# A change to a kernel

A Trainium2 kernel in Tile for eight cores. Each change is traced through the code before it is run; then its result is given, and at the end why.

## The inputs

From the reference program:

~~~python
kernel_name = 'mk_vit_tower_d1_tok_img1024_r4_b16b6e'
~~~

The reference program's inputs, by name, type and shape, before any split over the cores:

~~~text
x: bfloat16 [32, 3, 224, 224]
L0_tok_W: bfloat16 [256, 588]
L0_tok_b: bfloat16 [256]
L0_attn_wq: bfloat16 [256, 256]
L0_attn_wk: bfloat16 [256, 64]
L0_attn_wv: bfloat16 [256, 64]
L0_attn_wo: bfloat16 [256, 256]
L0_ffn_clip_x: bfloat16 [1]
L0_ffn_clip_down: bfloat16 [1]
L0_ffn_w_gate: bfloat16 [704, 256]
L0_ffn_w_up: bfloat16 [704, 256]
L0_ffn_w_down: bfloat16 [256, 704]
~~~

## The kernel

This version passes the check below. Parts that the changes do not touch are left out, as marked.

~~~python
import numpy as np
import concourse.bass as bass
from concourse import mybir
from concourse.libnrt import PhysicalAddress, get_dma_mask_from_physical, logical_to_physical_core_id
BF = mybir.dt.bfloat16
F16 = mybir.dt.float16
F32 = mybir.dt.float32
I16 = mybir.dt.int16
ALU = mybir.AluOpType
ACTF = mybir.ActivationFunctionType
X = mybir.AxisListType.X
POOL = mybir.EngineType.Pool
SP = mybir.EngineType.SP
NB = 4
NI = 704
NIC = 6
def input_shard_spec():
    r = ("core_a", "core_b", "hbm")
    return {
        "x": (r, None, None, None),
        "L0_ffn_w_gate": (r, None),
        "L0_ffn_w_up": (r, None),
        "L0_ffn_w_down": (r, None),
    }
# ... lines 25 to 43 left out
BIAS = {'Ta': 2.0, 'v': -43.0, 'qd0': -51.0, 'lnxn': -20.5, 'lnxn2': -19.5, 'nbxn': -31.0, 'qd1': -37.5, 'fq': 0.0, 'nbxn2': 2.5, 'Tb0': 47.0, 'ex': -22.5, 'nmxn': -5.0, 'an1': -7.5, 'Cb2': -1.5, 'vd': 10.5, 'Cb1': -76.5, 'agxn': -10.5, 'kz0': -55.0, 'fd': -7.0, 'Cb0': 21.5, 'Tc': 14.5, 'bnxn2': 18.5, 'tok': -8.5, 'wo': 9.5, 'bnxn': -1.0, 'kd': 21.5, 'an0': -52.0, 'as': -53.0, 'kz1': 4.0, 'Tb2': 0.5, 'agxn2': 51.5, 'mx': 8.0, 'nmxn2': -66.0, 'q1': 8.5, 'Tb1': -61.5, 'h1': 1.0, 'Cc': 80.5, 'Ca': 85.0, 'hc': -18.5, 'kz2': 26.5, 'kz3': 51.0, 'k': -28.0, 'q0': 2.0, 'sc': -0.5, 'pv': -1.5, 'mix@': -38.5, 'v@3': -90.5, 'bnxn2@3': 133.5, 'lnxn@2': -39.0, 'an1@0': -113.0, 'wo@0': -35.0, 'Ta@3': -36.5, 'Cb2@1': 102.0, 'nmxn@2': -51.5, 'sc@3': 8.0, 'an0@0': 39.5, 'nbxn2@2': -91.5, 'kd@2': -38.5, 'qd0@0': -83.0, 'Cb0@3': -23.5, 'kz1@0': 27.5, 'Cb1@3': -196.0, 'Cc@2': 87.5, 'qd0@1': -69.5, 'qd0@2': -29.5, 'qd0@3': -138.5, 'bnxn@0': -130.5, 'h1@0': 105.0, 'h1@1': 8.5, 'h1@2': -68.5, 'h1@3': 74.5, 'q1@1': -19.5, 'wo@2': -128.5, 'qd1@3': -17.5, 'nbxn2@1': 10.0, 'g1@3': -92.5, 'fq@': -5.5, 'vd@1': 144.5, 'nmxn2@0': -120.5, 'nmxn2@1': 21.0, 'nmxn2@2': -105.0, 'nmxn2@3': -61.5, 'k@0': -65.5, 'kz3@3': -10.0, 'nbxn2@0': 0.0, 'vd@0': 62.5, 'vd@2': 28.5, 'vd@3': -22.0, 'kz0@0': -172.5, 'agxn2@0': 164.5, 'wo@1': 58.0, 'wo@3': 2.5, 'Tb2@1': 8.0, 'mxl@3': -58.5, 'q1@3': 109.5, 'tok@2': -36.0, 'mx@2': -43.0, 'kz2@1': 19.0, 'mx@1': -100.0, 'bnxn@1': -53.0, 'ex@2': -137.5, 'fd@': -92.5, 'nmxn@0': 25.5, 'nmxn@1': 147.0, 'nmxn@3': -32.5, 'wt@': 99.5, 'agxn@1': 59.5, 'bnxn@2': 71.0, 'bnxn@3': -125.0, 'q0@3': 36.0, 'Cc@0': 148.0, 'Cc@1': 194.5, 'Cc@3': 76.5, 'kz3@1': 86.0, 'bnxn2@2': 36.0, 'Ca@0': 62.5, 'Ca@1': 70.0, 'Ca@2': -23.0, 'Ca@3': 132.5, 'lnxn2@0': 6.5, 'Ta@0': 65.0, 'hc@0': -123.0, 'wm@3': -135.0, 'sc@0': -3.0, 'lnxn@0': -58.5, 'as@3': -41.0, 'kz2@0': 2.0, 'Cb2@0': -148.5, 'tok@0': 145.0, 'Tc@0': 10.5, 'agxn2@1': 157.5, 'qd1@0': -131.5, 'lnxn@1': -19.5, 'Tb2@2': 24.0, 'q0@0': -41.0, 'mx@0': -145.0, 'an1@1': 26.5, 'lnxn@3': 2.0, 'an1@3': -111.0, 'ex@1': 32.5, 'sc@1': -5.5, 'bnxn2@0': -63.5, 'bnxn2@1': -76.0, 'kz0@1': -112.5, 'kz0@2': -58.5, 'kz0@3': 16.0, 'Ta@1': 39.5, 'Ta@2': 43.0, 'g3@3': -49.0, 'agxn@2': 5.0, 'hc@3': -81.0, 'kd@0': -2.5, 'qd1@1': -50.5, 'qd1@2': -61.5, 'agxn2@2': -20.0, 'agxn2@3': 69.0, 'kz3@0': 121.5, 'hc@1': -10.5, 'lnxn2@3': -8.0, 'lnxn2@1': -113.0, 'lnxn2@2': 9.5, 'kz1@2': -64.5, 'nbxn@3': -107.5, 'tok@1': -60.5, 'ptf@3': -150.0, 'v@1': -64.5, 'v@0': -132.0, 'v@2': -75.5, 'wrep@': 111.0, 'Tb2@0': 49.5, 'Tb0@3': 63.0, 'nbxn@1': -177.5, 'ex@3': -96.5, 'pv@1': -27.0, 'loc@3': 89.5, 'Tc@2': 100.5, 'Cb2@2': 25.5, 'kd@1': 35.5, 'kz2@2': 43.0, 'q0@1': -1.5, 'q0@2': 30.0, 'as@1': -59.0, 'kz2@3': 125.0, 'Tb1@3': -92.5, 'kz1@3': -6.5, 'g2@3': -59.5, 'an1@2': 93.5, 'wc@': 33.0, 'k@3': -2.5, 'an0@2': 34.5, 'nbxn@2': 23.5, 'pv@3': 6.5, 'an0@1': -162.0, 'hc@2': -100.5, 'an0@3': -42.0, 'Tc@1': 5.5, 'Tc@3': 211.0, 'k@1': -124.5, 'k@2': -22.0, 'ex@0': -24.0, 'kz3@2': 115.0, 'kz1@1': 38.5, 'q1@2': 59.0, 'pv@2': -40.5, 'kd@3': -67.5, 'as@0': -32.0, 'as@2': -87.0, 'q1@0': 8.5, 'sc@2': -4.0, 'agxn@0': 21.5, 'agxn@3': -44.0, 'pv@0': -72.5, 'tok@3': -12.5}
PRIO, FORCE = [55, 198, 54, 286, 259, 199, 51, 203, 251, 288, 86, 82, 83, 52, 86, 41, 94, 102, 234, 58, 100, 37, 42, 261, 260, 261, 85, 210, 309, 93, 109, 166, 308, 161, 107, 227, 306, 97, 324, 88, 325, 110, 287, 285, 204, 205, 281, 257, 250, 53, 59, 60, 252, 251, 36, 39, 283, 252, 192, 38, 289, 241, 187, 40, 57, 56, 61, 62, 194, 302, 186, 301, 87, 146, 185, 299, 91, 165, 162, 249, 85, 150, 147, 180, 101, 168, 82, 316, 164, 179, 80, 231, 151, 217, 111, 237, 172, 177, 98, 134, 153, 179, 111, 141, 219, 220, 280, 197, 118, 228, 245, 314, 67, 64, 303, 305, 27, 304, 293, 114, 282, 218, 284, 193, 298, 251, 235, 102, 101, 300, 240, 236, 160, 264, 169, 83, 171, 263, 78, 148, 113, 77, 82, 258, 315, 152, 178, 145, 180, 112, 138, 233, 183, 76, 133, 232, 182, 89, 124, 143, 155, 84, 188, 68, 319, 142, 173, 79, 119, 123, 184, 83, 121, 139, 154, 89, 159, 122, 224, 74, 120, 225, 244, 292, 66, 196, 30, 69, 115, 70, 28, 95, 19, 21, 16, 279, 33, 192, 189, 163, 149, 240, 309, 242, 309, 312, 262, 307, 321, 230, 310, 156, 323, 190, 221, 140, 175, 229, 226, 243, 220, 135, 176, 158, 207, 90, 131, 117, 223, 81, 130, 116, 167, 75, 127, 128, 206, 91, 136, 219, 31, 129, 297, 99, 211, 132, 296, 92, 294, 195, 209, 73, 213, 126, 216, 91, 212, 17, 20, 295, 22, 268, 18, 29, 15, 14, 11, 48, 32, 96, 3, 248, 47, 200, 170, 144, 137, 317, 181, 311, 320, 320, 174, 247, 322, 125, 253, 157, 313, 294, 71, 291, 318, 90, 65, 222, 63, 290, 254, 214, 49, 80, 269, 212, 208, 72, 268, 267, 255, 106, 269, 215, 50, 105, 191, 24, 25, 267, 256, 108, 278, 269, 239, 104, 202, 269, 238, 99, 279, 270, 277, 44, 103, 201, 34, 26, 273, 13, 246, 4, 272, 276, 8, 5, 35, 9, 6, 45, 43, 1, 2, 7, 265, 266, 0, 275, 46, 271, 10, 12, 274, 23], {20: "PL", 115: "DVE", 119: "DVE", 133: "ACT", 142: "PL", 143: "DVE", 208: "DVE", 218: "PL", 269: "PL", 293: "PL", 298: "ACT", 339: "DVE"}
class Plan:
    LAT, SAME, WIN = 0.2, {"PE": 0.0}, 0.05
    def __init__(self, pools, bias):
        self.ops, self.pools, self.bias, self.image, self.chain = [], dict(pools), bias, "", {}
    def op(self, eng, dur, prio, fn, deps=(), alloc=(), free=(), rel=0.0, tag=""):
        engs = eng if isinstance(eng, dict) else {eng: dur}
        alt = isinstance(eng, dict)
        full = f"{tag}@{self.image}"
        prio += self.bias.get(full, self.bias.get(tag, 0.0))
        n = len(self.ops)
        if PRIO:
            prio = PRIO[n]
        if n in FORCE:
            engs = {FORCE[n]: engs[FORCE[n]]}
        self.ops.append(dict(e=engs, alt=alt, p=prio, fn=fn, deps=sorted(set(deps)), al=list(alloc), fr=list(free), rel=rel, tag=full, i=len(self.ops)))
        return len(self.ops) - 1
# ... lines 62 to 114 left out
    def emit(self):
        for i in self.order():
            o = self.ops[i]
            if o["alt"]:
                o["fn"](self.eng[i])
            else:
                o["fn"]()
def kernel(tc, ins, outs):
# ... lines 123 to 125 left out
    groups = [list(range(8))]
    V, S, G, T = nc.vector, nc.scalar, nc.gpsimd, nc.tensor
# ... lines 128 to 131 left out
    identf_d = nc.inline_tensor(ident_np, name="identf")
    mask_d = nc.inline_tensor(mask_np.astype(ml_dtypes.bfloat16), name="maskb")
    ones_d = nc.inline_tensor(np.ones((1, 14336), dtype=ml_dtypes.bfloat16), name="onesrow")
    with tc.sbuf_pool(name="const", bufs=1) as cp:
        def ct(shape, dt, name):
            return cp.tile(shape, dt, name=name)
        identb = ct([128, 128], BF, "identb_s")
        ident16 = ct([128, 128], F16, "ident16_s")
        identf = ct([128, 128], F32, "identf_s")
# ... lines 141 to 152 left out
        sig = ct([128, 2], F32, "sig")
# ... lines 154 to 175 left out
        mx1 = ct([128, NB], F32, "mx1")
        loc1 = ct([1, 1], F32, "loc1")
        red1 = ct([128, 1], F32, "red1")
        red2 = ct([128, 1], F32, "red2")
# ... lines 180 to 182 left out
        ones1 = ct([1, 128], F32, "ones1")
        osig = ct([1, 2, 128], F32, "osig")
# ... lines 185 to 194 left out
        def load_x(eng, b, q, c):
            eng.dma_start(
                x_s[42 * q + 14 * c:42 * q + 14 * c + 14, b, :, 0:224 - q],
                ins["x"][b, c, :, q:224].rearrange("(g i) w -> i g w", i=14))
# ... lines 199 to 222 left out
        def fallback():
            with tc.psum_pool(name="fb_s", bufs=1) as fs, tc.psum_pool(name="fb_t", bufs=1) as ft, tc.psum_pool(name="fb_o", bufs=1) as fo, \
                    tc.psum_pool(name="fb_m", bufs=1) as fm, tc.sbuf_pool(name="fb_w", bufs=1) as fw:
                mask = fw.tile([128, 768], BF, name="f_mask")
                nc.sync.dma_start(mask[:], mask_d[:])
                with tc.For_i(0, NB) as b:
                    kz = fw.tile([128, 4, 256], F16, name="f_kz")
                    qx = fw.tile([128, 4, 256], F16, name="f_qx")
                    va = fw.tile([128, 2, 4, 17], F16, name="f_va")
                    hb = fw.tile([128, 2, 256], F32, name="f_h")
                    h1b = fw.tile([128, 2, 256], F32, name="f_h1")
# ... lines 234 to 238 left out
                    at = fw.tile([128, 2, 256], F16, name="f_at")
                    with tc.For_i(0, 4) as c:
                        qc = fw.tile([128, 256], F16, name="f_qc")
                        V.tensor_copy(qc[:].unsqueeze(1), qx[:, bass.ds(c, 1)])
                        atc = fw.tile([128, 2, 64], F16, name="f_atc")
                        for st in range(2):
                            po = fo.tile([128, 4, 32], F32, name="f_po")
                            ps = fs.tile([128, 4, 256], F32, name="f_ps")
# ... lines 247 to 249 left out
                            m = fw.tile([128, 4], F32, name="f_m")
                            V.tensor_reduce(m[:], ps[:], X, ALU.max)
                            sh = fw.tile([128, 4, 256], F32, name="f_sh")
                            V.tensor_tensor(sh[:], ps[:], m[:].unsqueeze(2).broadcast_to([128, 4, 256]), ALU.subtract)
                            p = fw.tile([128, 4, 256], BF, name="f_p")
                            S.activation(p[:], sh[:], ACTF.Exp, scale=0.25)
                            pt = ft.tile([128, 4, 256], BF, name="f_pt")
# ... lines 257 to 259 left out
                            pT = fw.tile([128, 4, 256], BF, name="f_pT")
# ... lines 261 to 264 left out
                            rc = fw.tile([128, 4], F32, name="f_rc")
# ... lines 266 to 268 left out
                    def transposed(src, dst):
                        pt = ft.tile([128, 2, 256], F16, name="f_pt")
                        for t in range(2):
                            for k in range(2):
                                T.transpose(pt[:, k, 128 * t:128 * t + 128], src[:, t, 128 * k:128 * k + 128], ident16[:])
                        V.tensor_copy(dst, pt[:])
                    aT = fw.tile([128, 2, 256], F16, name="f_aT")
                    transposed(at, aT[:])
                    xn = fw.tile([128, 2, 256], F16, name="f_xn")
                    for t in range(2):
                        pw = fm.tile([128, 256], F32, name="f_pw")
# ... lines 280 to 283 left out
                        st6 = fw.tile([128, 6], F32, name="f_st")
                        mv = fw.tile([128, 2], F32, name="f_mv")
                        rs = fw.tile([128, 1], F32, name="f_rs")
# ... lines 287 to 289 left out
                        S.activation(rs[:], rs[:], ACTF.Exp, scale=-0.5)
                        V.tensor_scalar(xn[:, t, :], h1, mv[:, 0:1], rs[:], ALU.subtract, ALU.mult)
                    V.tensor_copy(h1_s[:, one], h1b[:].unsqueeze(1))
                    V.tensor_reduce(mx1[:, one], xn[:].rearrange("p t d -> p (t d)"), X, ALU.max, apply_absolute_value=True)
                    x2b = fw.tile([128, 2, 256], F16, name="f_x2")
                    transposed(xn, x2b[:])
                    V.tensor_copy(x2T[:, :, bass.ds(256 * b, 256)], x2b[:])
                V.tensor_reduce(red1[:], mx1[:], X, ALU.max)
                ptf = fm.tile([1, 128], F32, name="f_pf")
                T.transpose(ptf[:], red1[:], identf[:])
                locf = fw.tile([1, 1], F32, name="f_loc")
                V.tensor_reduce(locf[:], ptf[:], X, ALU.max)
                G.tensor_copy(loc1[:], locf[:])
        ENG = {mybir.EngineType.PE, mybir.EngineType.Activation, mybir.EngineType.DVE, POOL}
# ... lines 304 to 308 left out
        with pm_ as pm, pS_ as pS, pO_ as pO, wp_ as wp, pp_ as pp_pool, tc.manual_schedule(engines=ENG):
            PE, ACT, DVE, PL = "PE", "ACT", "DVE", "PL"
            P = Plan({"ps": 2, "po": 1, "mm": 3, "pp": 4}, BIAS)
            def copy_on(e, dst, src):
                (S.copy if e == ACT else V.tensor_copy)(dst, src)
            fill0 = G.to_reg(0.0)
            dmy = pO.tile([128, 512], F32, name="po")
            def warm(n):
                for _ in range(n):
                    T.matmul(dmy[:], wz[:, 0:128], wz[:], start=True, stop=True)
            warm(8)
            TG = ((0, 2), (2, 4), (4, 6), (6, 7))
            wrep = P.op(DVE, 0.37, -101, lambda: V.tensor_copy(wt_n[:, :, 588:1175], wt_n[:, :, 1:588]), rel=12.4, tag="wrep")
            wpt, wTx, o = {}, [], wrep
            for grp, (n0, n1) in enumerate(TG):
                def f(grp=grp, n0=n0, n1=n1):
                    wpt[grp] = (pS, pS, pm, pO)[grp].tile([128, 2, 256], BF, name=("ps", "ps", "mm", "po")[grp])
                    for n in range(n0, n1):
                        for ec in range(2):
                            s_ = wt_n[:, ec].rearrange("p (m s) -> p m s", s=14)[:, :, 2 * n]
                            T.transpose(wpt[grp][0:85, n - n0, 128 * ec:128 * ec + 128], s_, identb[:])
# ... lines 330 to 333 left out
            def warm_more():
                wm = pS.tile([128, 2, 512], F32, name="ps")
                for _ in range(5):
                    T.matmul(wm[:, 0, :], wz[:, 0:128], wz[:], start=True, stop=True)
            P.op(PE, 1.07, -99, warm_more, deps=[o], alloc=[("ps", "wm0")], free=["wm0"], tag="wm0")
            wq5 = wq_n[:].rearrange("p c (h t d) -> p c h t d", h=16, t=2)
            wx5 = wqx[:].rearrange("p c (h u t d) -> p c h u t d", h=16, u=2, t=2)
            wk5 = wkv_n[:, :, 0:64].rearrange("p c (h t d) -> p c h t d", h=4, t=2)
            wkx6 = wkx[:].rearrange("p c n (h u t d) -> p c n h u t d", h=4, u=2, t=2)
            def f():
                for c in range(2):
                    G.tensor_copy(wx5[:, c, :, 0], wq5[:, c])
                    G.tensor_copy(wx5[:, c, :, 1, 1], wq5[:, c, :, 0])
                    G.tensor_copy(wx5[:, c, :, 1, 0], wq5[:, c, :, 1])
            wqo = P.op(PL, 1.7, -90, f, rel=16.6)
            def f():
                G.memset(eps[:], 1e-5)
                G.memset(kzs[0][:].bitcast(mybir.dt.uint32), 0)
                for va in vas:
                    G.memset(va[:, :, :, 16:17], 1.0)
            P.op(PL, 1.0, -91, f)
            def f():
                G.memset(ones1[:], 1.0)
                G.memset(onesc[:], 1.0)
                G.memset(mhalf[:], -0.5)
                G.memset(dq[:, 640:704], 0.0)
                G.memset(wsc[:, :, 5:6], 0.0)
                G.memset(hr[0:64, 5, :], 0.0)
                for kz in kzs[1:]:
                    G.memset(kz[:].bitcast(mybir.dt.uint32), 0)
            P.op(PL, 2.0, -80, f, rel=15.0)
            def f():
                for c in range(2):
                    for u in range(2):
                        V.tensor_copy(wkx6[:, c, 0, :, u], wk5[:, c])
                        V.tensor_copy(wkx6[:, c, 1, :, u, 1], wk5[:, c, :, 0])
                        V.tensor_copy(wkx6[:, c, 1, :, u, 0], wk5[:, c, :, 1])
            wko = P.op(DVE, 1.0, -90, f, rel=17.0)
            def absmax(dst2, src, n):
                for i, sg in enumerate((1.0, -1.0)):
                    V.tensor_scalar(junk[:, 0:n], src, sg, -3.0e38, ALU.mult, ALU.max, accum_out=dst2[:, i:i + 1])
            D = [dict() for _ in range(NB)]
            def tile_ops(b):
                d = D[b]
                def new(key, shape, dt, pool=None, name=None):
                    d[key] = (pool or wp).tile(shape, dt, name=name or key)
                    return d[key]
                return d, new
            def ln_ops(b, pr, src, dstkey, dep, deps_src, eng):
                d, new = tile_ops(b)
                def st():
                    st_ = new("st" + dstkey, [128, 2, 6], F32)
                    new("mv" + dstkey, [128, 2, 2], F32)
                os_ = []
                for t in range(2):
                    def f(t=t):
                        if "st" + dstkey not in d:
                            st()
                        V.bn_stats(d["st" + dstkey][:, t, :], src[:, t, :])
                    os_.append(P.op(DVE, 0.34, pr + 0.01 * t, f, deps=deps_src[t], tag="bn" + dstkey))
                def f():
                    for t in range(2):
                        V.bn_aggr(d["mv" + dstkey][:, t, :], d["st" + dstkey][:, t, :])
# ... lines 397 to 403 left out
                    def f(e):
                        rs = new("rs" + dstkey, [128, 2], F32)
                        if e == ACT:
                            S.activation(rs[:], d["mv" + dstkey][:, :, 1], ACTF.Ln, bias=eps[:])
                            S.activation(rs[:], rs[:], ACTF.Exp, scale=-0.5)
                        else:
                            G.tensor_scalar(rs[:], d["mv" + dstkey][:, :, 1], 1e-5, None, ALU.add)
                            G.tensor_tensor(rs[:], rs[:], mhalf[:], ALU.pow)
# ... lines 412 to 414 left out
                    def f(e=DVE, t=t):
                        if dstkey not in d:
                            new(dstkey, [128, 2, 256], F16)
                        rs, mv, dst = d["rs" + dstkey], d["mv" + dstkey], d[dstkey]
                        (G if e == PL else V).tensor_scalar(dst[:, t, :], src[:, t, :], mv[:, t, 0:1], rs[:, t:t + 1], ALU.subtract, ALU.mult)
                    outs_.append(P.op({DVE: 0.33} if fixed else {DVE: 0.33, PL: 1.19}, 0, pr + 0.6, f, deps=[o] + (outs_ if fixed else []), tag="nm" + dstkey))
                return outs_
            def transpose_ops(b, pr, srckey, dst_fn, deps, tag):
                d, new = tile_ops(b)
                def f():
                    pt = new("pt" + tag, [128, 2, 256], F16, pool=pm, name="mm")
                    src = d[srckey]
                    for t in range(2):
                        for k in range(2):
                            T.transpose(pt[:, k, 128 * t:128 * t + 128], src[:, t, 128 * k:128 * k + 128], ident16[:])
                o = P.op(PE, 0.27, pr, f, deps=deps, alloc=[("mm", ("pt", tag, b))], tag="T" + tag)
                return P.op({ACT: 0.48} if tag == "c" and b == NB - 1 else {DVE: 0.33, ACT: 0.48}, 0, pr, lambda e: copy_on(e, dst_fn(), d["pt" + tag][:]), deps=[o], free=[("pt", tag, b)], tag="C" + tag)
            XREL = (15.4, 20.0, 23.5, 26.8)
            def pre_ops(b, pr):
                d, new = tile_ops(b)
                o = None
                for n, (j0, j1) in enumerate(TG):
                    def f(j0=j0, j1=j1, n=n):
                        if n == 0:
                            d["ph"] = [pm.tile([128, 512], F32, name="mm") for _ in range(2)]
                        for m in range(j0, j1):
                            K = 85 if m == 6 else 84
                            for hf in range(2):
                                lhsT = x_s[0:K, b, 8 * hf:8 * hf + 8, :].rearrange("p g (x j) -> p g x j", j=14)[:, :, :, 2 * m]
                                T.matmul(d["ph"][hf][:, 0:256], lhsT, wT[0:K, m, :], start=(m == 0), stop=(m == 6))
                    o = P.op(PE, 0.266 * (j1 - j0), pr, f, deps=[wTx[n]] + ([] if o is None else [o]), rel=XREL[b],
                             alloc=[("mm", ("ph", b, 0)), ("mm", ("ph", b, 1))] if n == 0 else [], tag="tok")
                if b == 0:
                    def f():
                        wm = pS.tile([128, 2, 512], F32, name="ps")
                        for _ in range(8):
                            T.matmul(wm[:, 0, :], wz[:, 0:128], wz[:], start=True, stop=True)
# ... lines 452 to 458 left out
                for cc in range(2):
                    def f(cc=cc):
                        pq = new(f"pq{cc}", [128, 512], F32, pool=pm, name="mm")
                        for u in range(2):
                            for k in range(2):
                                T.matmul(pq[:, 256 * u:256 * u + 256], wqx[:, k, 128 * (2 * cc + u):128 * (2 * cc + u) + 128], d["xT"][:, k, :], start=(k == 0), stop=(k == 1))
                    o = P.op(PE, 0.53, pr + 3 + cc, f, deps=[xT, wqo], alloc=[("mm", ("q", b, cc))], tag=f"q{cc}")
                    def f(cc=cc):
                        if cc == 0:
                            d["qx"] = qxs[b]
                        V.tensor_tensor(d["qx"][:, 2 * cc:2 * cc + 2, :], d[f"pq{cc}"][:].rearrange("p (u s) -> p u s", u=2), tab[:, 0:256].unsqueeze(1).broadcast_to([128, 2, 256]), ALU.mult)
# ... lines 470 to 474 left out
                def f():
                    pk = new("pk", [128, 512], F32, pool=pm, name="mm")
                    for u in range(2):
                        for k in range(2):
                            T.matmul(pk[:, 256 * u:256 * u + 256], wkx[:, k, u, :], d["xT"][:, k, :], start=(k == 0), stop=(k == 1))
# ... lines 480 to 483 left out
                    def f(e=DVE, j=j):
                        r = slice(32 * j, 32 * j + 32)
                        (G if e == PL else V).tensor_tensor(kzs[b][r, j, :], d["ktmp"][r, 0:256], d["ktmp"][r, 256:512], ALU.add)
                    kd.append(P.op({DVE: 0.2} if b == 0 else {DVE: 0.2, PL: 0.62}, 0, pr + 2.95, f, deps=[o], tag=f"kz{j}"))
                def f():
                    pv = new("pv", [128, 512], F32, pool=pm, name="mm")
                    for t in range(2):
                        for k in range(2):
                            T.matmul(pv[:, 64 * t:64 * t + 64], d["xT"][:, k, 128 * t:128 * t + 128], wkv_n[:, k, 64:128], start=(k == 0), stop=(k == 1))
# ... lines 493 to 495 left out
            def mask_on_pe(it):
                return False
            def attn_ops(b, qd, kd, vd, pr):
                d, new = tile_ops(b)
                an = []
                for it in range(8):
# ... lines 502 to 504 left out
                    def f(it=it, c=c, jp=jp, onpe=onpe):
                        ps = new(f"ps{it}", [128, 2, 512], F32, pool=pS, name="ps")
                        for u in range(2):
                            kz, qx = kzs[b], d["qx"]
                            j = 2 * jp + u
                            if onpe:
                                T.matmul(ps[:, u, 0:256], identb[:], mask[:, 0:256], start=True, stop=False, skip_group_check=True)
                            o0 = ps[:, u, 0:512].rearrange("p (a s) -> p a s", a=2)[:, :, 0:128]
                            T.matmul(o0, kz[:, j, 0:128], qx[:, c, :], start=not onpe, stop=True, skip_group_check=True)
                            T.matmul(ps[:, u, 128:256], kz[:, j, 128:256], qx[:, c, 128:256], start=not onpe, stop=True, skip_group_check=True)
                    o = P.op(PE, 0.68 if onpe else 0.40, pr + it - 1, f, deps=[qd[c // 2], kd[2 * jp], kd[2 * jp + 1]] + P.chain.get("sc", []), alloc=[("ps", ("s", b, it))], tag="sc")
                    P.chain["sc"] = [o]
                    if b == NB - 1 and it == 7:
                        def f():
                            wm = pm.tile([128, 512], F32, name="mm")
                            for _ in range(5):
                                T.matmul(wm[:], wz[:, 0:128], wz[:], start=True, stop=True)
# ... lines 522 to 525 left out
                        def f(it=it):
                            diag = d[f"pp{it}"][:, :, 0:256].rearrange("p u (a s) -> p u a s", a=2)
                            G.affine_select(diag, diag, pattern=[[0, 2], [0, 2], [1, 128]], compare_op=ALU.is_ge, fill=fill0, base=0, channel_multiplier=-1)
                        o = P.op(PL, 0.6, pr + it - 1, f, deps=[o], tag="as")
                    def f(it=it, hh=hh, ccc=ccc, jp=jp):
                        if it % 4 == 0:
                            new(f"po{hh}", [128, 2, 8, 17], F32, pool=pO, name="po")
                        pp, va, po = d[f"pp{it}"], vas[b], d[f"po{hh}"]
                        for u in range(2):
                            j = 2 * jp + u
                            hl = 4 * ccc + j
                            T.matmul(po[:, 0, hl, :], pp[:, u, 0:128], va[:, 0, j, :], start=True, stop=True, skip_group_check=True)
                            T.matmul(po[:, 1, hl, :], pp[:, u, 256:384], va[:, 0, j, :], start=True, stop=False, skip_group_check=True)
                            T.matmul(po[:, 1, hl, :], pp[:, u, 128:256], va[:, 1, j, :], start=False, stop=True, skip_group_check=True)
# ... lines 540 to 542 left out
                        def f(hh=hh):
                            if "at" not in d:
                                new("at", [128, 2, 256], F16)
                            V.tensor_tensor(d["at"][:].rearrange("p t (x h d) -> p t x h d", x=2, h=8)[:, :, hh], d[f"po{hh}"][:, :, :, 0:16], recs[:, b, hh].unsqueeze(3).broadcast_to([128, 2, 8, 16]), ALU.mult)
# ... lines 547 to 549 left out
            def post_ops(b, an, pr):
# ... lines 551 to 553 left out
                for hh in ((0, 1) if last else (2,)):
                    ks = (0, 1) if hh == 2 else (hh,)
                    def f(hh=hh, ks=ks):
                        pt = new(f"ptb{hh}", [128, 2, 256], F16, pool=pm, name="mm")
                        for t in range(2):
                            for k in ks:
                                T.transpose(pt[:, k, 128 * t:128 * t + 128], d["at"][:, t, 128 * k:128 * k + 128], ident16[:])
                    o = P.op(PE, 0.13 * len(ks), pr + (-2.5 if hh == 0 else 0), f, deps=an if hh == 2 else an[hh:hh + 1], alloc=[("mm", ("b", hh, b))], tag=f"Tb{hh}")
                    def f(e, hh=hh, ks=ks):
                        if "aT" not in d:
                            new("aT", [128, 2, 256], F16)
                        copy_on(e, d["aT"][:, ks[0]:ks[-1] + 1, :], d[f"ptb{hh}"][:, ks[0]:ks[-1] + 1, :])
                    aT.append(P.op({DVE: 0.2 if last else 0.33, ACT: 0.27 if last else 0.48}, 0, pr + (-2.5 if hh == 0 else 0), f, deps=[o], free=[("b", hh, b)], tag=f"Cb{hh}"))
                def f():
                    pw_ = new("pw", [128, 512], F32, pool=pm, name="mm")
                    for t in range(2):
                        for k in range(2):
                            T.matmul(pw_[:, 256 * t:256 * t + 256], d["aT"][:, k, 128 * t:128 * t + 128], wo_s[:, k, :], start=(k == 0), stop=(k == 1))
                o = P.op(PE, 0.53, pr + 1, f, deps=aT, alloc=[("mm", ("w", b))], tag="wo")
                if last:
                    def f():
                        d["wm"] = pm.tile([128, 512], F32, name="mm")
                        for _ in range(6):
                            T.matmul(d["wm"][:], wz[:, 0:128], wz[:], start=True, stop=True)
                    P.op(PE, 1.3, pr + 1.5, f, deps=[o], alloc=[("mm", "wm")], free=["wm"], tag="wm")
                hs = []
                for t in range(2):
                    hs.append(P.op(DVE, 0.34, pr + 1 + 0.01 * t, lambda t=t: V.tensor_tensor(h1_s[:, b, t, :], d["pw"][:, 256 * t:256 * t + 256], h_s[:, b, t, :], ALU.add), deps=[o] + hs, free=[("w", b)] if t == 1 else [], tag="h1"))
                nrm = ln_ops(b, pr + 2, h1_s[:, b], "xn2", None, [[hs[0]], [hs[1]]], DVE if last else ACT)
                def f():
                    V.tensor_reduce(mx1[:, b:b + 1], d["xn2"][:].rearrange("p t d -> p (t d)"), X, ALU.max, apply_absolute_value=True)
                    if last:
                        V.tensor_reduce(red1[:], mx1[:], X, ALU.max)
                o = P.op(DVE, 0.75 if last else 0.6, pr + (2.8 if last else 4), f, deps=nrm, tag="mxl" if last else "mx")
                if last:
                    def f():
                        d["ptf"] = pm.tile([1, 128], F32, name="mm")
                        T.transpose(d["ptf"][:], red1[:], identf[:])
                    o = P.op(PE, 0.12, pr + 2.9, f, deps=[o], alloc=[("mm", "ptf")], tag="ptf")
                    def f():
                        wm = pm.tile([128, 512], F32, name="mm")
                        for _ in range(3):
                            T.matmul(wm[:], wz[:, 0:128], wz[:], start=True, stop=True)
                    P.op(PE, 0.1, pr + 2.9, f, deps=[o], alloc=[("mm", "wm4")], free=["wm4"], tag="wm4")
                    P.op(DVE, 0.2, pr + 2.9, lambda: V.tensor_reduce(loc1[:], d["ptf"][:], X, ALU.max), deps=[o], free=["ptf"], tag="loc")
                tc_ = transpose_ops(b, pr + 3, "xn2", lambda: x2T[:, :, 256 * b:256 * b + 256], nrm, "c")
                if last:
                    def f():
                        wm = pm.tile([128, 512], F32, name="mm")
                        for _ in range(6):
                            T.matmul(wm[:], wz[:, 0:128], wz[:], start=True, stop=True)
                    P.op(PE, 1.3, pr + 2.7, f, deps=[tc_ - 1], alloc=[("mm", "wm2")], free=["wm2"], tag="wm2")
            def chain(eng, steps, prio, tag):
                o = None
                for n, (dur, fn) in enumerate(steps):
                    o = P.op(dur if isinstance(dur, dict) else eng, dur, prio, fn, deps=[] if o is None else [o], rel=WR, tag=f"{tag}{n}")
                return o
            def fw_q():
                return chain(DVE, [
                    (0.6, lambda: V.tensor_reduce(am[:], gu_l[:], X, ALU.max, apply_absolute_value=True)),
                    (0.08, lambda: V.tensor_scalar(asc[:], am[:], 1.0 / 127.0, None, ALU.mult)),
                    (0.08, lambda: V.reciprocal(iw[:], asc[:])),
                    (0.2, lambda: V.tensor_scalar(gu16[:, 0, :], gu_l[:, 0, :], iw[:, 0:1], None, ALU.mult)),
                    (0.2, lambda: V.tensor_scalar(gu16[:, 1, :], gu_l[:, 1, :], iw[:, 1:2], None, ALU.mult)),
                    ({DVE: 0.2, ACT: 0.56, PL: 0.36}, lambda e: (S.copy if e == ACT else G.tensor_copy if e == PL else V.tensor_copy)(guq[:], gu16[:]))], 8, "fq")
            def fd_q():
                return chain(DVE, [
                    (0.8, lambda: V.tensor_reduce(amd[:, 0:1], d_l[:], X, ALU.max, apply_absolute_value=True)),
                    (0.07, lambda: V.tensor_scalar(amd[:, 1:2], amd[:, 0:1], 1.0 / 127.0, None, ALU.mult)),
                    (0.08, lambda: V.reciprocal(amd[:, 2:3], amd[:, 1:2])),
                    (0.32, lambda: V.tensor_scalar(d16[:], d_l[:], amd[:, 2:3], None, ALU.mult)),
                    ({DVE: 0.3, ACT: 0.68}, lambda e: S.activation(dq[:, 0:640], d16[:, 0:640], ACTF.Copy, scale=amd[:, 1:2]) if e == ACT else V.tensor_scalar(dq[:, 0:640], d16[:, 0:640], amd[:, 1:2], None, ALU.mult)),
                    ({DVE: 0.15, PL: 0.37}, lambda e: (G if e == PL else V).tensor_scalar(dq[:, 704:768], d16[:, 640:704], amd[:, 1:2], None, ALU.mult))], 10, "fd")
            fwd = {}
            def fw_t():
                pt = fwd["pt"] = pm.tile([128, 4, 88], BF, name="mm")
                for k in range(2):
                    for kk in range(2):
                        T.transpose(pt[:, 2 * k + kk, :], guq[:, k, 128 * kk:128 * kk + 128], identb[0:88, 0:88])
            def fr_t():
                pr = fwd["pr"] = pm.tile([1, 2, 88], F32, name="mm")
                for k in range(2):
                    T.transpose(pr[0:1, k, :], asc[:, k:k + 1], identf[0:88, 0:88])
            def fd_t():
                pt = pm.tile([128, 6, 32], BF, name="mm")
                for c in range(NIC):
                    T.transpose(pt[:, c, :], dq[:, 128 * c:128 * c + 128], identb[0:32, 0:32])
                fwd["pd"] = pt
            gat = {}
            def f_send():
                cm = tc.collective(replica_groups=groups, shared_outs=[wguT[:], wdT[:], wscr[:]], sems=1)
                cc = cm.__enter__()
                (recv,) = cc.sems
                inc = 0
                inc += cc.remote_dma_broadcast_einops(wguT[:].rearrange("p q (r f) -> p q r f", r=8), gT_l[:], remote_sem=recv, repeat="R p q f -> S p q R f")
                inc += cc.remote_dma_broadcast_einops(wdT[:], dT_l[:], remote_sem=recv, repeat="R p f -> S p R f")
                inc += cc.remote_dma_broadcast_einops(wscr[:].rearrange("p k (r f) -> p k r f", r=8), scr_l[:], remote_sem=recv, repeat="R p k f -> S p k R f")
                gat["v"] = (cm, cc, recv, inc)
            def f_recv():
                cm, cc, recv, inc = gat["v"]
                cc.wait_inc(recv, inc, acquire=[wguT[:], wdT[:], wscr[:]])
                cm.__exit__(None, None, None)
            def f_scale():
                for k in range(2):
                    for c in range(NIC):
                        p0, n = (0, 128) if c < 5 else (64 * k, 64)
                        nc.sync.dma_start(wsc[p0:p0 + n, k, c:c + 1], wscr[:, k, 128 * c:128 * c + n].rearrange("o (p f) -> o p f", f=1))
            def sigma():
                S.activation(sig[:], clip[:], ACTF.Exp, scale=-1.0)
            def osig_():
                for k in range(2):
                    G.tensor_scalar(osig[:, k, :], ones1[:], sig[0:1, k:k + 1], None, ALU.mult)
            WR = 21.5
            def f_loads():
                for k, nm in enumerate(["L0_ffn_w_gate", "L0_ffn_w_up"]):
                    nc.gpsimd.dma_start(gu_l[:, k, :], ins[nm][:, :])
                nc.gpsimd.dma_start(d_l[:], ins["L0_ffn_w_down"][:, :])
                nc.gpsimd.dma_start(identf[:], identf_d[:])
            P.op(PL, 1.8, -85, f_loads, deps=[wqo], tag="fl")
            fq = fw_q()
            dqo = fd_q()
            sg = P.op(ACT, 0.1, 12, sigma, rel=30.0)
            sg = P.op(DVE, 0.08, 12, lambda: V.tensor_scalar(sig[:], sig[:], 1.0, 127.0, ALU.add, ALU.mult), deps=[sg], tag="sg1")
            sg = P.op(DVE, 0.08, 12, lambda: V.reciprocal(sig[:], sig[:]), deps=[sg], tag="sg2")
            P.op(PL, 0.8, 30, osig_, deps=[sg], tag="sg3")
            o = P.op(PE, 0.3, 12, fw_t, deps=[fq], alloc=[("mm", "fw")])
            e1 = P.op({DVE: 0.45, ACT: 0.4}, 0, 12, lambda e: copy_on(e, gT_l[:], fwd["pt"][:]), deps=[o], free=["fw"])
            o = P.op(PE, 0.3, 13, fr_t, deps=[fq], alloc=[("mm", "fr")])
            e2 = P.op(DVE, 0.25, 13, lambda: V.tensor_copy(scr_l[:], fwd["pr"][:]), deps=[o], free=["fr"])
            o = P.op(PE, 0.3, 13, fd_t, deps=[dqo], alloc=[("mm", "fd")])
            e3 = P.op(DVE, 0.2, 13, lambda: V.tensor_copy(dT_l[:], fwd["pd"][:].rearrange("p c e -> p (c e)")), deps=[o], free=["fd"])
            snd = P.op(PL, 0.6, 14, f_send, deps=[e1, e2, e3])
            net = P.op("NET", 4.5, 0, lambda: None, deps=[snd], tag="net")
            rcv = P.op(PL, 0.2, 22, f_recv, deps=[net])
            P.op("SP", 9.0, 24, f_scale, deps=[rcv])
            def f_mix():
                for k in range(2):
                    for w in range(2):
                        G.tensor_copy(wmix[:, k, 64 * w:64 * w + 64], wguT[:, 2 * w + k, 640:704])
# ... lines 693 to 698 left out
            def guard1():
                rv = recs[:].rearrange("p b x t h -> p (b x t h)")
                V.scalar_tensor_tensor(gsel[:], rv, 1e30, gsel[:], ALU.is_lt, ALU.mult, accum_out=gcnt[:])
            def guard2():
                gat["g"] = pm.tile([1, 1], F32, name="mm")
                T.matmul(gat["g"][:], gcnt[:], onesc[:], start=True, stop=True)
            o = P.op(DVE, 0.14, 8 * NB + 9.5, lambda: V.tensor_scalar(gsel[:], recs[:].rearrange("p b x t h -> p (b x t h)"), 1e-30, None, ALU.is_gt), deps=an, tag="g0")
            o = P.op(DVE, 0.2, 8 * NB + 9.5, guard1, deps=[o], tag="g1")
            o = P.op(PE, 0.1, 8 * NB + 9.5, guard2, deps=[o], alloc=[("mm", "g")], tag="g2")
            P.op(DVE, 0.06, 8 * NB + 9.5, lambda: V.tensor_copy(gflag[:], gat["g"][:]), deps=[o], free=["g"], tag="g3")
            P.emit()
            good = nc.values_load(gflag[0:1, 0:1], min_val=0, max_val=32 * NB * 128)
        with tc.If(good < 32 * NB * 128):
            fallback()
        ENG2 = {mybir.EngineType.PE, mybir.EngineType.Activation, mybir.EngineType.DVE, POOL}
        def global_max(mx, which, nm, wp, pO, warm):
            if which == 0:
                loc = loc1
            else:
                V.tensor_reduce(red2[:], mx, X, ALU.max)
                ptf = pO.tile([1, 128], F32, name="po")
                T.transpose(ptf[:], red2[:], identf[:])
                loc = cp.tile([1, 1], F32, name="loc" + nm)
                V.tensor_reduce(loc[:], ptf[:], X, ALU.max)
            warm(0)
            every = cp.tile([1, 8, 1], F32, name="every" + nm)
            with tc.collective(replica_groups=groups, shared_outs=[every[:]], sems=1) as cc:
                (recv,) = cc.sems
                inc = cc.remote_dma_broadcast_einops(every[:], loc[:], remote_sem=recv, repeat="R p f -> S p R f")
                cc.wait_inc(recv, inc, acquire=[every[:]])
            pb = pO.tile([128, 8], F32, name="po")
            T.matmul(pb[:], osig[:, which, :], every[:].rearrange("p r f -> p (r f)"), start=True, stop=True)
            s_ = cp.tile([128, 1], F32, name="s" + nm)
            inv = cp.tile([128, 1], F32, name="inv" + nm)
            V.tensor_reduce(s_[:], pb[:], X, ALU.max)
            V.reciprocal(inv[:], s_[:])
            warm(1)
            return s_, inv
        hq = cp.tile([128, NIC, 1024], BF, name="hq")
        mx2 = cp.tile([128, 8], F32, name="mx2")
        sc1 = cp.tile([128, 2, NIC], F32, name="sc1")
        with tc.psum_pool(name="ps_x", bufs=2) as pO, tc.sbuf_pool(name="workx", bufs=2) as wp, tc.manual_schedule(engines=ENG2):
            dm = pO.tile([128, 512], F32, name="dm")
            def warm1(n):
                for _ in range((0, 3)[n]):
                    T.matmul(dm[:], wz[:, 0:128], wz[:], start=True, stop=True)
            S.activation(wp.tile([128, 1], F32, name="tl")[:], red1[:], ACTF.Silu)
            s1, inv1 = global_max(mx1[:], 0, "1", wp, pO, warm1)
            q16 = x_s[:, 0].rearrange("p g f -> p (g f)")[:, 0:2048].bitcast(I16).rearrange("p (a f) -> p a f", a=4)
            def q_to16(tq, k):
                V.tensor_scalar(q16[:, 2 * tq + k, :], x2T[:, k, 512 * tq:512 * tq + 512], inv1[:], 127.0, ALU.mult, ALU.min)
            def q_clip(tq, k):
                V.tensor_scalar(x2q[:, k, 512 * tq:512 * tq + 512], q16[:, 2 * tq + k, :], -128.0, 127.0, ALU.max, ALU.min)
            S.activation(q16[:, 2, :], x2T[:, 0, 512:1024], ACTF.Copy, scale=inv1[:])
            q_to16(0, 0)
# ... lines 754 to 760 left out
        with tc.psum_pool(name="ps_g", bufs=2) as pg, tc.psum_pool(name="ps_u", bufs=2) as pu, tc.sbuf_pool(name="work2", bufs=2) as w2, tc.manual_schedule(engines=ENG2):
            def gu_mm(ps, w, c, tqs):
                for tq in tqs:
                    sl = slice(512 * tq, 512 * tq + 512)
                    for k in range(2):
                        T.matmul(ps[:, sl], wguT[:, w + k, 128 * c:128 * c + 128], x2q[:, k, sl], start=(k == 0), stop=(k == 1))
            def act(c, g_, sil, sl):
                S.activation(sil[:, sl], g_[:, sl], ACTF.Silu, scale=sc1[:, 0, c:c + 1])
            def mul(c, u_, sil, sl):
                V.scalar_tensor_tensor(hr[:, c, sl], u_[:, sl], sc1[:, 1, c:c + 1], sil[:, sl], ALU.mult, ALU.mult)
            def act_abs(c):
                ab = w2.tile([128, 1024], BF, name="ab")
                S.activation(ab[:], hr[:, c, :], ACTF.Abs)
                return ab
            def pmax(ab, col):
                V.tensor_scalar(junk[:], ab[:], 1.0, -3.0e38, ALU.mult, ALU.max, accum_out=mx2[:, col:col + 1])
            def tiles():
                return (pg.tile([128, 1024], F32, name="g_"), pu.tile([128, 1024], F32, name="u_"), w2.tile([128, 1024], BF, name="sil"))
            half = [slice(0, 512), slice(512, 1024)]
            full = slice(0, 1024)
            sil = w2.tile([128, 1024], BF, name="sil")
            for hf in range(2):
                gu = (pg, pu)[hf].tile([128, 512], F32, name=("g_", "u_")[hf])
# ... lines 784 to 797 left out
            for hf in range(2):
                g_ = pg.tile([128, 512], F32, name="g_")
                u_ = pu.tile([128, 512], F32, name="u_")
                sil = w2.tile([128, 512], BF, name="sil")
# ... lines 802 to 810 left out
            ab = w2.tile([128, 512], BF, name="ab")
            S.activation(ab[:], hr[:, 4, half[0]], ACTF.Abs)
            dm = pg.tile([128, 512], F32, name="g_")
# ... lines 814 to 817 left out
        with tc.psum_pool(name="ps_o2", bufs=1) as pO, tc.psum_pool(name="ps_d", bufs=5) as pd, tc.sbuf_pool(name="work3", bufs=3) as wp:
            ev = [cp.tile([128, 8, 256], BF, name=f"everyo{u}") for u in range(8)]
            o_s = [cp.tile([128, 256], BF, name=f"o_s{u}") for u in range(8)]
            with tc.manual_schedule(engines=ENG2):
                dm = pO.tile([128, 512], F32, name="dm")
                def warm2(n):
                    for _ in range((2, 1)[n]):
                        T.matmul(dm[:], wz[:, 0:128], wz[:], start=True, stop=True)
                s2, inv2 = global_max(mx2[:, 0:7], 1, "2", wp, pO, warm2)
                def quant(u):
                    q16 = wp.tile([128, NIC, 128], I16, name="q16b")
                    sl = slice(128 * u, 128 * u + 128)
                    V.tensor_scalar(q16[:], hr[:, :, sl], inv2[:], 127.0, ALU.mult, ALU.min)
                    V.tensor_scalar(hq[:, :, sl], q16[:], -128.0, None, ALU.max)
                def down(u):
                    pdt = pd.tile([128, 256], F32, name="pdt")
                    for c in range(NIC):
                        T.matmul(pdt[:], hq[:, c, 128 * u:128 * u + 128], wdT[:, :, 32 * c:32 * c + 32], start=(c == 0), stop=(c == NIC - 1))
                    return pdt
                def fin(u, pdt):
                    b, t = divmod(u, 2)
                    V.scalar_tensor_tensor(o_s[u][:], pdt[:], s2[:], h1_s[:, b, t, :], ALU.mult, ALU.add)
# ... lines 840 to 848 left out
            with tc.collective(replica_groups=groups, shared_outs=[e[:] for e in ev], sems=len(pieces), stream="gather") as cc:
                for arm in tc.SwitchCoreId([POOL, SP], n=128):
# ... lines 851 to 854 left out
                    if r == 0:
                        cc.wait_entry_barrier(synchronizes=[e[:] for e in ev])
                        tot = 0
                        for rr in range(1, 8):
                            s_ = logical_to_physical_core_id(base + rr, arm.node_id_4, trn_type="TRN2")
                            tot += bin(get_dma_mask_from_physical(s_, dphys)).count("1")
                        def own(u):
                            nc.sync.dma_start(oview[u // 2, u % 2][:, 0], o_s[u][:])
                        own(0)
                        own(1)
                        for n, (u, p0, p1) in enumerate(pieces):
                            cc.wait_inc(cc.sems[n], tot, acquire=[ev[u][p0:p1]])
                            nc.sync.dma_start(oview[u // 2, u % 2][p0:p1, 1:8], ev[u][p0:p1, 1:8, :])
                            if 0 < u < 7:
# ... lines 869 to 874 left out
~~~

## The check

Each version is built for the chip and then run in the instruction-level simulator with its race detector on. The run must end, and the outputs must be finite and agree with the reference within bounds. A version can fail by a data race, a semaphore race, a deadlock, NaN or inf, wrong values, a read of memory that it has not written, or a refusal by the build. The simulator fills memory that was never written with NaN and refuses most reads of bytes that still belong to an earlier tile. Tile gives a tile its slot at its first write; tiles of one tag take their slots in the order in which the code first writes them, while other ready work may be reordered; a deadlock over slots is found when the kernel is built.

## Change 1, to the kernel above

~~~diff
--- before.py
+++ after.py
@@ -174,14 +174,16 @@
         x2T = ct([128, 2, 1024], F16, "x2T")
         x2q = ct([128, 2, 1024], BF, "x2q")
         mx1 = ct([128, NB], F32, "mx1")
-        loc1 = ct([1, 1], F32, "loc1")
-        red1 = ct([128, 1], F32, "red1")
-        red2 = ct([128, 1], F32, "red2")
+        loc1 = ct([128, 1], F32, "loc1")
+        tr1 = ct([128, 32], F32, "tr1")
+        red1 = tr1[:, 0:1]
+        trT = ct([128, 32], F32, "trT")
+        red2 = tr1[:, 0:1]
         junk = ct([128, 1024], BF, "junk")
         junk2 = ct([128, 512], BF, "junk2")
         recs = ct([128, NB, 2, 2, 8], F32, "recs")
-        ones1 = ct([1, 128], F32, "ones1")
-        osig = ct([1, 2, 128], F32, "osig")
+        ones1 = ct([128, 128], F32, "ones1")
+        osig = ct([128, 2, 128], F32, "osig")
         wz = ct([128, 512], BF, "wz")
         onesc = ct([128, 1], F32, "onesc")
         mhalf = ct([128, 2], F32, "mhalf")
@@ -295,11 +297,8 @@
                     transposed(xn, x2b[:])
                     V.tensor_copy(x2T[:, :, bass.ds(256 * b, 256)], x2b[:])
                 V.tensor_reduce(red1[:], mx1[:], X, ALU.max)
-                ptf = fm.tile([1, 128], F32, name="f_pf")
-                T.transpose(ptf[:], red1[:], identf[:])
-                locf = fw.tile([1, 1], F32, name="f_loc")
-                V.tensor_reduce(locf[:], ptf[:], X, ALU.max)
-                G.tensor_copy(loc1[:], locf[:])
+                V.transpose(trT[:], tr1[:])
+                V.tensor_reduce(loc1[:], trT[:], X, ALU.max)
         ENG = {mybir.EngineType.PE, mybir.EngineType.Activation, mybir.EngineType.DVE, POOL}
         pm_ = tc.psum_pool(name="ps_mm", bufs=3)
         pS_ = tc.psum_pool(name="ps_s", bufs=2)
@@ -354,6 +353,7 @@
             P.op(PL, 1.0, -91, f)
             def f():
                 G.memset(ones1[:], 1.0)
+                G.memset(tr1[:], 0.0)
                 G.memset(onesc[:], 1.0)
                 G.memset(mhalf[:], -0.5)
                 G.memset(dq[:, 640:704], 0.0)
@@ -586,16 +586,13 @@
                         V.tensor_reduce(red1[:], mx1[:], X, ALU.max)
                 o = P.op(DVE, 0.75 if last else 0.6, pr + (2.8 if last else 4), f, deps=nrm, tag="mxl" if last else "mx")
                 if last:
-                    def f():
-                        d["ptf"] = pm.tile([1, 128], F32, name="mm")
-                        T.transpose(d["ptf"][:], red1[:], identf[:])
-                    o = P.op(PE, 0.12, pr + 2.9, f, deps=[o], alloc=[("mm", "ptf")], tag="ptf")
+                    o = P.op(DVE, 0.12, pr + 2.9, lambda: V.transpose(trT[:], tr1[:]), deps=[o], tag="ptf")
                     def f():
                         wm = pm.tile([128, 512], F32, name="mm")
                         for _ in range(3):
                             T.matmul(wm[:], wz[:, 0:128], wz[:], start=True, stop=True)
                     P.op(PE, 0.1, pr + 2.9, f, deps=[o], alloc=[("mm", "wm4")], free=["wm4"], tag="wm4")
-                    P.op(DVE, 0.2, pr + 2.9, lambda: V.tensor_reduce(loc1[:], d["ptf"][:], X, ALU.max), deps=[o], free=["ptf"], tag="loc")
+                    P.op(DVE, 0.2, pr + 2.9, lambda: V.tensor_reduce(loc1[:], trT[:], X, ALU.max), deps=[o], tag="loc")
                 tc_ = transpose_ops(b, pr + 3, "xn2", lambda: x2T[:, :, 256 * b:256 * b + 256], nrm, "c")
                 if last:
                     def f():
@@ -662,7 +659,7 @@
                 S.activation(sig[:], clip[:], ACTF.Exp, scale=-1.0)
             def osig_():
                 for k in range(2):
-                    G.tensor_scalar(osig[:, k, :], ones1[:], sig[0:1, k:k + 1], None, ALU.mult)
+                    G.tensor_scalar(osig[:, k, :], ones1[:], sig[:, k:k + 1], None, ALU.mult)
             WR = 21.5
             def f_loads():
                 for k, nm in enumerate(["L0_ffn_w_gate", "L0_ffn_w_up"]):
@@ -716,18 +713,19 @@
                 loc = loc1
             else:
                 V.tensor_reduce(red2[:], mx, X, ALU.max)
-                ptf = pO.tile([1, 128], F32, name="po")
-                T.transpose(ptf[:], red2[:], identf[:])
-                loc = cp.tile([1, 1], F32, name="loc" + nm)
-                V.tensor_reduce(loc[:], ptf[:], X, ALU.max)
+                V.transpose(trT[:], tr1[:])
+                loc = cp.tile([128, 1], F32, name="loc" + nm)
+                V.tensor_reduce(loc[:], trT[:], X, ALU.max)
             warm(0)
-            every = cp.tile([1, 8, 1], F32, name="every" + nm)
-            with tc.collective(replica_groups=groups, shared_outs=[every[:]], sems=1) as cc:
+            every = cp.tile([128, 8, 1], F32, name="every" + nm)
+            rows = every[0:128:32]
+            with tc.collective(replica_groups=groups, shared_outs=[rows], sems=1) as cc:
                 (recv,) = cc.sems
-                inc = cc.remote_dma_broadcast_einops(every[:], loc[:], remote_sem=recv, repeat="R p f -> S p R f")
-                cc.wait_inc(recv, inc, acquire=[every[:]])
-            pb = pO.tile([128, 8], F32, name="po")
-            T.matmul(pb[:], osig[:, which, :], every[:].rearrange("p r f -> p (r f)"), start=True, stop=True)
+                inc = cc.remote_dma_broadcast_einops(rows, loc[0:128:32, :], remote_sem=recv, repeat="R p f -> S p R f")
+                cc.wait_inc(recv, inc, acquire=[rows])
+            pb = pO.tile([128, 32], F32, name="po")
+            for i in range(4):
+                T.matmul(pb[:, 8 * i:8 * i + 8], osig[32 * i:32 * i + 1, which, :], every[32 * i:32 * i + 1].rearrange("p r f -> p (r f)"), start=True, stop=True)
             s_ = cp.tile([128, 1], F32, name="s" + nm)
             inv = cp.tile([128, 1], F32, name="inv" + nm)
             V.tensor_reduce(s_[:], pb[:], X, ALU.max)
~~~

### Trace

1. The hunks in order.
 - Constants: `loc1`, `ones1` and `osig` grow to 128 partitions. `tr1` and `trT` are new `[128, 32]` F32. `red1` and `red2` both become `tr1[:, 0:1]`.
 - Fallback: the PE transpose through tag `f_pf`, the tile `f_loc` and the G copy go. A DVE transpose and a reduce into `loc1` come.
 - Plan memset op: adds `G.memset(tr1[:], 0.0)`.
 - `post_ops`: the `ptf` op moves from PE to DVE and drops its `mm` slot. `loc` reads `trT`.
 - `osig_`: the scalar becomes `sig[:, k:k+1]`.
 - `global_max`: one `po` tile goes, `every` becomes `[128, 8, 1]`, and the broadcast covers rows 0, 32, 64, 96. `pb` becomes `[128, 32]`, filled by four matmuls.

2. Space. A `[1, N]` SBUF tile already reserves its bytes on all partitions, so widening partitions adds nothing. New are `tr1` and `trT`, 128 bytes each per partition, less `red1` and `red2`. This is small.

3. Do the index-keyed lists `PRIO` and `FORCE` still line up? One `P.op` is replaced by one `P.op` at the same place, twice, and no op is added or dropped. A FORCE entry on the old `ptf` would have had to name "PE", and no entry does. `loc` was and stays DVE. The alloc `("mm", "ptf")` and the free `["ptf"]` leave together, so the slot account of "mm" balances. The body of `order` is left out.

4. Who writes `tr1` before `V.transpose(trT[:], tr1[:])`? Column 0 comes from `V.tensor_reduce(red1[:], mx1[:], ...)`, columns 1 to 31 from the memset. Could the memset be emitted after the reduce and wipe column 0? The same function zeroes `kzs[1:]`, which must precede the `kz` adds of images 1 to 3. The reduce depends on the last image's normalisation, after those adds. The version before the change passes, and its values need that function emitted ahead of those adds, so the memset comes before the reduce, and Tile tracks the write-after-write.

5. Transpose arithmetic. The Trainium skill's VectorE page says the DVE transposes independent 32x32 blocks. Block q gives `trT[32q + j, i] = tr1[32q + i, j]`. Row 0 holds partitions 0..31's maxima, row 32 holds 32..63, row 64 holds 64..95, row 96 holds 96..127. The other rows hold zeros, which are written and finite. The reduce over X puts the four quadrant maxima in `loc1` at partitions 0, 32, 64 and 96. Both tiles are SBUF, F32, with both dims multiples of 32. That page shows bf16 timings and does not state a rule on 4-byte elements; no printed line contradicts the use.

6. Aliasing of `red1` and `red2`. `S.activation(... red1[:], ACTF.Silu)` reads column 0 before the second `global_max` writes `red2`. Both are accesses to the one tile `tr1`, so Tile orders the later write. Columns 1 to 31 stay zero for the second transpose. `trT` is rewritten after its first reduce, on DVE with tracked dependencies.

7. `osig_`. `sig[:]` is written whole by `S.activation(sig[:], clip[:], ...)` and by two whole-tile DVE ops, so every partition of `sig` has a writer. The fill of `clip` is in an omitted part; the full-tile read of `clip` was there before. `osig` on 128 partitions then holds the constant in each row, and `ones1` is memset whole.

8. The collective. `rows = every[0:128:32]` and `loc[0:128:32, :]` are both `[4, ...]`, and the einops pattern takes p = 4. The stride is in dim 0, where a DMA takes its partitions. `inc` comes from the same call and `wait_inc(recv, inc, acquire=[rows])` uses it, so the wait takes the count that this call returns. All four rows read later lie in `rows`. How the builder treats a stepped partition dim in the remote call is not printed; nothing printed refuses it.

9. The four matmuls, by hand.
 - i = 0: lhsT `osig[0:1, which, :]`, rhs `every[0:1]`, output `pb[:, 0:8]`, bytes 0 to 31 of the bank.
 - i = 1: operands at partition 32, output `pb[:, 8:16]`.
 - i = 2: operands at partition 64, output `pb[:, 16:24]`.
 - i = 3: operands at partition 96, output `pb[:, 24:32]`, bytes 96 to 127.
 
 Each has K = 1, M = 128, N = 8. Starts 0, 32, 64, 96 are legal row positions. `pb` is one tile of 128 bytes per partition, so all four write the same bank in all four quadrants.

10. Does `start=True` on each spoil earlier columns? It clears bits over the bank, not data, and nothing accumulates afterwards. The values would be right: 32 products whose maximum is the old maximum.

11. Can two of these writes be in flight at once? The operands' start partitions select row groups 0, 1, 2, 3, and the Trainium skill's TensorE page states that matmuls in distinct row groups run concurrently, starting about 4 ns apart. Queue order therefore does not separate them. Its PSUM page states that different row tiles cannot access one PSUM bank at the same time and that software must synchronise them; it measured error 1004 at 4 or more fp32 columns, and here there are 8. Is a wait put in between? All four are TensorE instructions on one tile, where Tile gives queue order only, which is not enough across row tiles. The loop has no other instruction between them. The earlier code had a single matmul on partition 0, so the conflict is new. Disjoint columns do not help, since the hazard is per bank and quadrant.

12. Remaining places. `V.tensor_reduce(s_[:], pb[:], ...)` waits on the matmuls through Tile. In `ps_o2` with bufs 1, tag `po` is now used once rather than twice, so no slot cycle arises. In the fallback, `loc1` moves from G to DVE, with tracked accesses.

13. Weighing. The transposes, aliasing, counts and slots close. The finding is the four row-tile matmuls into the single bank of `pb`, met on every schedule at the first `global_max`, with nothing ordering their writes. The forecast is a PSUM bank conflict reported as a race. What remains open is whether the checker models concurrency across row tiles for K = 1 F32 operands; without that, the values would agree.

Verdict before the run: it fails with a data race (chance of passing: 27 in 100).

### Result

The version failed with a data race.

~~~text
concourse.bass_interp.WorkerRaceCondition: Worker process crashed during simulation: 2 (exit code 1), 3 (exit code 1), 6 (exit code 1), 7 (exit code 1)
Worker 2 raised bass_rust.PsumBankConflict: PSUM bank conflict (core 1): PE WRITE(po_1480) and the earlier PE WRITE(po_1480) both use PSUM bank 2, partitions 0-31, and nothing orders them: the earlier instruction is PE instruction #1142 and engine PE is only synchronized with PE instructions through #1141. PSUM collision: two Tensor Engine matmuls from different row tiles (stationary operands at SBUF partitions 0 and 32, tiling mode 32x128) write the same PSUM bank quadrant (partitions 0-127 and 0-127) without ordering. The PE array runs different row tiles of one tiling mode concurrently; on  [cut]
Prior Instruction I-1481 :  PE Matmult wait:S[Activation_88]>=65 out=[dt.float32@po_1480_set:[[32, 128], [1, 8]]] in=[dt.float32@every1_1475_set:[[8, 1], [1, 8]], dt.float32@osig_143_set:[[256, 1], [1, 128]]] start_tensor_calc=True stop_tensor_calc=True tile_size=(32, 128) tile_position=(0, 0)  layer=timed_kernel
Current Instruction I-1482 :  PE Matmult out=[dt.float32@po_1480_set+8:[[32, 128], [1, 8]]] in=[dt.float32@every1_1475_set+256:[[8, 1], [1, 8]], dt.float32@osig_143_set+8192:[[256, 1], [1, 128]]] start_tensor_calc=True stop_tensor_calc=True tile_size=(32, 128) tile_position=(32, 0)  layer=timed_kernel
Prior Instruction Traceback:
File "kernel.py", line 744, in kernel
s1, inv1 = global_max(mx1[:], 0, "1", wp, pO, warm1)
File "kernel.py", line 728, in global_max
T.matmul(pb[:, 8 * i:8 * i + 8], osig[32 * i:32 * i + 1, which, :], every[32 * i:32 * i + 1].rearrange("p r f -> p (r f)"), start=True, stop=True)
~~~

## Trying a fix

Step 11 found it: po_1480 is `pb`, and I-1481 and I-1482 are its matmuls from row tiles 0 and 32, both in bank 2; the message is cut afterwards. One full-height matmul over a block-diagonal operand removes the row tiles and keeps the four-row broadcast.

~~~diff
--- before.py
+++ after.py
@@ -725,6 +725,8 @@
                 cc.wait_inc(recv, inc, acquire=[rows])
             pb = pO.tile([128, 32], F32, name="po")
+            G.memset(trT[:], 0.0)
             for i in range(4):
-                T.matmul(pb[:, 8 * i:8 * i + 8], osig[32 * i:32 * i + 1, which, :], every[32 * i:32 * i + 1].rearrange("p r f -> p (r f)"), start=True, stop=True)
+                V.tensor_copy(trT[32 * i:32 * i + 1, 8 * i:8 * i + 8], every[32 * i:32 * i + 1].rearrange("p r f -> p (r f)"))
+            T.matmul(pb[:], osig[:, which, :], trT[:], start=True, stop=True)
             s_ = cp.tile([128, 1], F32, name="s" + nm)
             inv = cp.tile([128, 1], F32, name="inv" + nm)
~~~

One matmul writes `pb`, so no second row tile can meet it. Each column of `trT` holds one received value and 127 zeros, so its sum is the old product. Unwritten rows of `every` stay unread, and `trT` is free after its reduce into `loc`, tracked by Tile. No space is added. The remaining risk is a later fault in the stepped broadcast that the conflict hid. Chance of passing: 84 in 100.

The patched version passed the check.

The pass confirms that one full-height matmul into `pb` removes the conflict, in the simulator only, as the patched version was not run on a chip. The patch cures the fault, since no second row tile writes the bank. It keeps the DVE transposes and the stepped broadcast. It gives up the direct read of `every` by the PE: four DVE copies now stand between arrival and matmul, with a Pool memset before them. That each sum is the old product also needs `sig` to hold the same values at partitions 0, 32, 64 and 96 and finite values elsewhere. The fill of `clip`, from which they come, is in left-out lines, so this rests on the pass.

## Why change 1 failed

The deciding rule is in the message and in the Trainium skill's PSUM page: different row tiles may not write one bank and quadrant at the same time, and software must order them. Before the change, the single matmul on partition 0 had no partner in another row tile.

The fault is expected on a chip as well: that page measured error 1004 for row tiles at 4 or more fp32 columns, and these have 8 (this kernel not run on a chip).

The trace in hindsight. The forecast before the first run was right. Step 11 decided it, and the starts and columns of step 9 hold.

Step 13's open doubt, whether the checker models row-tile concurrency for K = 1 F32 operands, is settled: it does. Step 8's doubt about the stepped partition dim is settled for the build and the simulator: the patched version keeps the stepped `rows` and passes with right values. Step 5 left the F32 DVE transpose open; the patched version keeps it and passes in the simulator. Step 3 named `order` as left out, and the forecast did not rest on it.

To carry over. When matmuls run in different row tiles, as small-K matmuls whose operands start at different 32-partition offsets do, check that no two from different row tiles of one tiling mode write the same PSUM bank and quadrant without a wait or an explicit drain between them; disjoint columns and PE queue order do not separate row tiles.
